# A change to a kernel

A Trainium2 kernel in raw Bass. Each change is traced through the code before it is run; then its result is given, and at the end why.

## The inputs

From the reference program:

~~~python
kernel_name = 'mk_hybrid_d1_jaxref_r8_bd9ab5'
~~~

The reference program's inputs, by name, type and shape:

~~~text
L0_attn_a_x: float32 [4, 1024, 256]
L0_attn_a_lora_start_indices: int32 [4]
L0_attn_a_Wq: float32 [256, 256]
L0_attn_a_Aq: float32 [4, 16, 256]
L0_attn_a_Bq: float32 [4, 256, 16]
L0_attn_a_Wk: float32 [256, 256]
L0_attn_a_Ak: float32 [4, 16, 256]
L0_attn_a_Bk: float32 [4, 256, 16]
L0_attn_a_Wv: float32 [256, 256]
L0_attn_a_Av: float32 [4, 16, 256]
L0_attn_a_Bv: float32 [4, 256, 16]
L0_attn_a_Wo: float32 [256, 256]
L0_attn_a_Ao: float32 [4, 16, 256]
L0_attn_a_Bo: float32 [4, 256, 16]
L0_attn_b_w_in: float32 [256, 1288]
L0_attn_b_conv_w: float32 [768, 4]
L0_attn_b_conv_b: float32 [768]
L0_attn_b_dt_bias: float32 [8]
L0_attn_b_A_log: float32 [8]
L0_attn_b_D: float32 [8]
L0_attn_b_norm_w: float32 [512]
L0_attn_b_w_out: float32 [512, 256]
L0_ffn_Wr: float32 [256, 4]
L0_ffn_br: float32 [4]
L0_ffn_Wg: float32 [4, 256, 1024]
L0_ffn_Wu: float32 [4, 256, 1024]
L0_ffn_Wd: float32 [4, 1024, 256]
~~~

## The kernel

This version passes the check below. Parts that the changes do not touch are left out, as marked.

~~~python
from contextlib import ExitStack
import numpy as np
import concourse.bass as bass
from concourse import mybir
F32 = mybir.dt.float32
F32R = mybir.dt.float32r
BF16 = mybir.dt.bfloat16
I32 = mybir.dt.int32
U32 = mybir.dt.uint32
ALU = mybir.AluOpType
ACT = mybir.ActivationFunctionType
AX = mybir.AxisListType.X
P = 128
BATCH, SEQ, D = 4, 1024, 256
DT = D // P
T = SEQ // P
NT = BATCH * T
# ... lines 18 to 21 left out
EXPERTS, FF = 4, 1024
SLOTS = NT + EXPERTS - 1
# ... lines 24 to 42 left out
class Steps:
    def __init__(self, eng, sem, base=0):
        self.eng, self.sem, self.base, self.n = eng, sem, base, 0
    def __call__(self, ins, wait=True):
        ins.then_inc(self.sem, 1)
        self.n += 1
        if wait:
            self.eng.wait_ge(self.sem, self.base + self.n)
def row_stats(nc, step, tiles, stats, mean_var, var_eps, done):
    for t, x in enumerate(tiles):
        step(nc.vector.bn_stats(stats[:, t], x), wait=t + 1 == len(tiles))
    step(nc.vector.memset(var_eps, 0.0), wait=False)
# ... lines 55 to 57 left out
def inverse_root(nc, out, x, C):
    return nc.gpsimd.tensor_tensor(out, x, C["minus_half"].to_broadcast(list(out.shape)), ALU.pow)
def attention(nc, X, C, A):
# ... lines 61 to 96 left out
    with ExitStack() as ctx:
        def sb(name, shape, dt=F32):
            return ctx.enter_context(nc.sbuf_tensor("a_" + name, shape, dt))
        def sem(name):
            return C["sems"]("a_" + name)
# ... lines 102 to 111 left out
        xn = spare[:, 7168:7680].rearrange("p (a d) -> p a d", a=2)
        xn_t = spare[:, 7680:8192].rearrange("p (a d) -> p a d", a=2)
        acc = probs[:, RING - 1, :]
        a_cat = sb("a_cat", [64, 4, D])
        w_t = sb("w_t", [P, 4, DT, D])
        b_t = sb("b_t", [64, 4, D])
        w_eff = sb("w_eff", [P, DT, 4, D])
# ... lines 119 to 133 left out
        heads_out = sb("heads_out", [P, T, D])
# ... lines 135 to 137 left out
        loaded, fixed, folded, cast, w_ready = (sem(n) for n in ("loaded", "fixed", "folded", "cast", "w_ready"))
        dve_step, wt_ps, wt_sb, sel_ready, wl_ps, wl_used = (
            sem(n) for n in ("dve_step", "wt_ps", "wt_sb", "sel_ready", "wl_ps", "wl_used"))
        xn_ready, xt_ps, xt_sb, qk_ps, rot_ready, v_copied = (
            sem(n) for n in ("xn_ready", "xt_ps", "xt_sb", "qk_ps", "rot_ready", "v_copied"))
        hi_ready, lo_ready, stack_ps, stack_sb, v_ps, again_dve = (
            sem(n) for n in ("hi_ready", "lo_ready", "stack_ps", "stack_sb", "v_ps", "again_dve"))
        score_ps, chunk_max, max_ready, again_ps, again_act = (
            sem(n) for n in ("score_ps", "chunk_max", "max_ready", "again_ps", "again_act"))
        shifted_ps, exp_done, pv_done, acc_sb, acc_t, normed = (
            sem(n) for n in ("shifted_ps", "exp_done", "pv_done", "acc_sb", "acc_t", "normed"))
        stats_ready, rstd_ready = sem("stats_ready"), sem("rstd_ready")
        ot_ps, ot_sb, proj_ps, x_added, half_turned = (
            sem(n) for n in ("ot_ps", "ot_sb", "proj_ps", "x_added", "half_turned"))
# ... lines 152 to 156 left out
        def _(sp):
            for m, name in enumerate("qkvo"):
# ... lines 159 to 163 left out
            sp.dma_start(starts_i[:], A["starts"].rearrange("(a n) -> a n", a=1).to_broadcast([64, ADAPTERS])
# ... lines 165 to 168 left out
        def _(dve):
# ... lines 170 to 188 left out
            for m in range(4):
                dve.wait_ge(wt_ps, 5 + m)
                nc.vector.tensor_copy(b_t[:, m], ps_e[0:64, m // 2, m % 2, 0:D]).then_inc(wt_sb, 1)
# ... lines 192 to 195 left out
            def choose(b):
                for m in range(4):
                    nc.vector.tensor_scalar(a_sel[:, m], a_cat[:, m], picked[:, 3, bass.ds(b, 1)], None,
                                            ALU.mult).then_inc(sel_ready, 1)
            def merge(b, m):
                dve.wait_ge(wl_ps, b * 4 + m + 1)
                nc.vector.tensor_tensor(w_eff[:, :, m, :], w_t[:, m], ps_m[:, m % 2].rearrange("p (t o) -> p t o", t=DT),
# ... lines 203 to 212 left out
            with dve.Fori(0, BATCH) as b:
                step = Steps(dve, dve_step, b * NSTEP)
                def norm(t):
                    if t >= 2:
                        dve.wait_ge(xt_ps, b * T + t - 1)
                    nc.vector.tensor_scalar(xn[:, t % 2], X[:, bass.ds(b * T + t, 1), :].rearrange("p a d -> p (a d)"),
                                            mean_var[:, bass.ds(b * T + t, 1), 0], rstd[:, bass.ds(b * T + t, 1)],
                                            ALU.subtract, ALU.mult
                                            ).then_inc(xn_ready, 1)
                def rotate(t):
# ... lines 223 to 226 left out
                    cos = rope[:, t, 0:1, :].to_broadcast([P, 2 * HEADS, DH])
# ... lines 228 to 232 left out
                    for odd in range(2):
                        last = nc.vector.tensor_tensor(
                            out[:, odd], pair[:, 1 - odd],
                            sin[:, odd:odd + 1, :].to_broadcast([P, 2 * HEADS, DH // 2]), ALU.mult)
# ... lines 237 to 244 left out
                def maxima(g, chunks, first):
                    for n, (i, u, c) in enumerate(chunks, first):
# ... lines 247 to 260 left out
                def fold(g):
# ... lines 262 to 266 left out
                    nc.vector.scalar_tensor_tensor(to[:, :, :, 33], peak[:, :, :, 0], -1.0,
                                                   to[:, :, :, 32].bitcast(F32), ALU.mult, ALU.subtract
                                                   ).then_inc(max_ready, 1)
                def collect(g):
# ... lines 271 to 273 left out
                    nc.vector.tensor_tensor(
                        heads_out[:, :, g * GROUP * DH:(g + 1) * GROUP * DH].rearrange("p t (u f) -> p t u f", f=DH),
                        at[:, :, 0:DH].rearrange("p (t u) f -> p t u f", u=GROUP),
                        recip[:].rearrange("p (t u) -> p t u", u=GROUP).unsqueeze(3).to_broadcast([P, T, GROUP, DH]),
# ... lines 278 to 299 left out
                for t in range(T):
# ... lines 301 to 303 left out
                    x = X[:, bass.ds(b * T + t, 1), :].rearrange("p a d -> p (a d)")
                    nc.vector.tensor_tensor(x, x, ps_e[:, t % 2, 0, 0:D], ALU.add).then_inc(x_added, 1)
# ... lines 306 to 309 left out
        def _(pool):
            pool.wait_ge(stats_ready, 1)
            inverse_root(nc, rstd[:], var_eps[:], C).then_inc(rstd_ready, 1)
            with pool.Fori(0, BATCH) as b:
                for t in range(T):
                    r = rot[:, t % 2].rearrange("p a (h d) -> p a h d", d=DH)
                    pool.wait_ge(hi_ready, b * T + t + 1)
                    q, k = q_tok[:, t], k_tok[:, t % 2]
                    nc.gpsimd.tensor_tensor(q[:, :, 48:64], r[:, 0], q[:, :, 0:16].bitcast(F32), ALU.subtract)
                    nc.gpsimd.tensor_tensor(k[:, :, 16:32], r[:, 1], k[:, :, 0:16].bitcast(F32), ALU.subtract
                                            ).then_inc(lo_ready, 1)
        @block.scalar
        def _(act):
            act.sem_inc(exp_done, 2)
            act.wait_ge(fixed, 4)
            with act.Fori(0, BATCH) as b:
                def turned(t):
# ... lines 327 to 329 left out
                    nc.scalar.copy(xn_t[:, t % 2], ps_e[:, 1, 0, 0:D]).then_inc(xt_sb, 1)
                def high(t):
# ... lines 332 to 336 left out
                    nc.scalar.copy(q[:, :, 0:2], r[:, 0].unsqueeze(2).to_broadcast(twice))
                    if t >= 2:
                        act.wait_ge(stack_ps, (b * T + t - 2) * 4 + 2)
                    nc.scalar.copy(k[:, :, 0:4:3], r[:, 1].unsqueeze(2).to_broadcast(twice)).then_inc(hi_ready, 1)
                def values(t):
                    act.wait_ge(v_ps, b * T + t + 1)
                    nc.scalar.copy(vals[:, t].rearrange("p (h c) -> p h c", c=17)[:, 0:HEADS, 0:DH],
                                   ps_e[:, 0, 1, 0:D].rearrange("p (h d) -> p h d", d=DH)).then_inc(v_copied, 1)
                def stack(t, n):
                    act.wait_ge(stack_ps, (b * T + t) * 4 + n + 1)
                    to = (k_st, q_st)[n // 2][:, 4 * (n % 2):4 * (n % 2) + 4, t * P:(t + 1) * P]
                    nc.scalar.copy(to, ps_a[:, n % 2].rearrange("p (c k) -> p c k", k=P)).then_inc(stack_sb, 1)
                turned(0)
                for s in range(T + 2):
# ... lines 351 to 355 left out
                    if 1 <= s <= T:
                        high(s - 1)
# ... lines 358 to 362 left out
                def again(g, n):
                    act.wait_ge(again_ps, (b * GROUPS + g) * 4 + n + 1)
                    nc.scalar.copy(q_st[:, 2 * g + n // 2, 512:1024], ps_m[:, 1, :]).then_inc(again_act, 1)
                def sums(g):
                    act.wait_ge(pv_done, (b * GROUPS + g) * T + T)
                    nc.scalar.copy(acc, ps_a[:].rearrange("p b q -> p (b q)")).then_inc(acc_sb, 1)
# ... lines 369 to 387 left out
                for t in range(T):
# ... lines 389 to 391 left out
                    nc.scalar.copy(ho_t[:, t % 2], ps_a[:, t % 2, 0:D]).then_inc(ot_sb, 1)
        @block.tensor
        def _(pe):
# ... lines 395 to 397 left out
            for m in range(4):
                for d in range(DT):
                    for o in range(2):
                        last = nc.tensor.transpose(ps_e[:, m // 2, m % 2, d * D + o * P:d * D + o * P + P],
# ... lines 402 to 411 left out
            def low_rank(b, m):
# ... lines 413 to 415 left out
                for d in range(DT):
                    last = nc.tensor.matmul(ps_m[:, m % 2, d * D:(d + 1) * D], a_sel[:, m, d * P:(d + 1) * P],
                                            b_t[:, m], start=(d == 0), stop=(d == DT - 1), skip_group_check=True)
# ... lines 419 to 421 left out
            with pe.Fori(0, BATCH) as b:
                pe.wait_ge(x_added, b * T + 1)
                pe.wait_ge(wl_used, b * 4 + 4)
                def turn(t):
                    pe.wait_ge(xn_ready, b * T + t + 1)
                    if t >= 1:
                        pe.wait_ge(xt_sb, b * T + t)
                    for d in range(DT):
                        last = nc.tensor.transpose(ps_e[:, 1, 0, d * P:(d + 1) * P],
                                                   xn[:, t % 2, d * P:(d + 1) * P], ident)
                    last.then_inc(xt_ps, 1)
# ... lines 433 to 443 left out
                def project_v(t):
# ... lines 445 to 447 left out
                    for d in range(DT):
                        last = nc.tensor.matmul(ps_e[:, 0, 1, 0:D], xn_t[:, t % 2, d * P:(d + 1) * P], w_eff[:, d, 2],
                                                start=(d == 0), stop=(d == DT - 1))
                    last.then_inc(v_ps, 1)
                def project_qk(t):
                    if t >= 2:
                        pe.wait_ge(rot_ready, b * T + t - 1)
                    for d in range(DT):
                        last = nc.tensor.matmul(qk_bank(t), xn_t[:, t % 2, d * P:(d + 1) * P],
                                                w_eff[:, d, 0:2].rearrange("p m o -> p (m o)"), start=(d == 0),
                                                stop=(d == DT - 1))
                    last.then_inc(qk_ps, 1)
                def scores(g, chunks, first):
                    for n, (i, u, c) in enumerate(chunks, first):
# ... lines 462 to 473 left out
                turn(0)
                for s in range(T + 3):
                    if s + 1 < T:
                        turn(s + 1)
# ... lines 478 to 528 left out
                        for u in range(GROUP):
                            done = nc.tensor.matmul(ps_a[32 * u:32 * u + 32, c, i0 * P - 512 * c:i1 * P - 512 * c],
                                                    vals[:, j, 17 * (g * GROUP + u):17 * (g * GROUP + u) + 32],
                                                    probs[:, (S * GROUP + u) % RING, i0 * P:i1 * P],
                                                    start=(j == 0), stop=(j == HALF * c + HALF - 1),
                                                    tile_position=(0, 32 * u))
                    if last:
                        done.then_inc(pv_done, 1)
                def turn_acc(g):
                    pe.wait_ge(acc_sb, b * GROUPS + g + 1)
                    for t in range(T):
                        last = nc.tensor.transpose(ps_a[:, t // 4, (t % 4) * P:(t % 4 + 1) * P],
                                                   acc[:, t * P:(t + 1) * P], ident)
                    last.then_inc(acc_t, 1)
                for n in range(4):
                    again(0, n)
                for S in range(GROUPS * T):
                    g, j = S // T, S % T
                    for u in range(GROUP):
                        n = j * GROUP + u
                        shifted(g, j, u)
                        if S >= 1:
                            parts = pieces((S - 1) % T)
                            if parts[u]:
                                weigh(S - 1, parts[u], not any(parts[u + 1:]))
                        if g >= 1 and n == 3:
                            turn_acc(g - 1)
                        if g + 1 < GROUPS:
                            if n == FIRST:
                                pe.wait_ge(again_dve, (b * GROUPS + g) * 2 + 2)
                                pe.wait_ge(again_act, (b * GROUPS + g) * 2 + 2)
                            scores(g + 1, falling[issued[n]:issued[n + 1]], issued[n])
                            if j == T - 1:
                                again(g + 1, u)
                weigh(GROUPS * T - 1, [(T - 1, T)], True)
                turn_acc(GROUPS - 1)
                low_rank(b + 1, 0)
                low_rank(b + 1, 1)
                pe.wait_ge(normed, b * GROUPS + GROUPS)
                def turn_out(t):
                    if t >= 2:
                        pe.wait_ge(ot_sb, b * T + t - 1)
                    for d in range(DT):
                        last = nc.tensor.transpose(ps_a[:, t % 2, d * P:(d + 1) * P], heads_out[:, t, d * P:(d + 1) * P],
                                                   ident)
                    last.then_inc(ot_ps, 1)
                turn_out(0)
                for t in range(T):
                    if t + 1 < T:
                        turn_out(t + 1)
                    pe.wait_ge(ot_sb, b * T + t + 1)
                    if t >= 2:
                        pe.wait_ge(x_added, b * T + t)
                    if t in (2, 4):
                        low_rank(b + 1, 1 + t // 2)
                    for d in range(DT):
                        last = nc.tensor.matmul(ps_e[:, t % 2, 0, 0:D], ho_t[:, t % 2, d * P:(d + 1) * P],
                                                w_eff[:, d, 3], start=(d == 0), stop=(d == DT - 1))
# ... lines 587 to 592 stand in the diff
        def sem(n):
            return C["sems"]("f_" + n)
        ps_g = ctx.enter_context(nc.psum_tensor(name + "ps_g", [P, 2, 512], F32))
        ps_u = ctx.enter_context(nc.psum_tensor(name + "ps_u", [P, 2, 512], F32))
        ps_h = ctx.enter_context(nc.psum_tensor(name + "ps_h", [P, 2, 512], F32))
# ... lines 598 to 603 stand in the diff
        stats = sb("stats", [P, NT, 6])
# ... lines 605 to 612 stand in the diff
        top_w = sb("top_w", [P, NT])
        hot = sb("hot", [P, NT, EXPERTS])
        taken = sb("taken", [P, NT])
        hot_b = sb("hot_b", [P, NT, EXPERTS], BF16)
        before_b = sb("before_b", [P, P], BF16)
        ones_b = sb("ones_b", [P, P], BF16)
        ones = sb("ones", [P, NT])
        upto = sb("upto", [P, NT, EXPERTS])
        place = sb("place", [P, NT, EXPERTS])
        over = sb("over", [P, EXPERTS, NT])
        tiles = sb("tiles", [P, EXPERTS])
        first = sb("first", [P, EXPERTS])
        slot = sb("slot", [P, NT])
        slot_i = sb("slot_i", [P, NT], U32)
        owner = sb("owner", [P, 2, SLOTS])
# ... lines 628 to 638 stand in the diff
            sem(n) for n in ("loaded", "w_loaded", "step_done", "stats_ready", "rstd_ready"))
        xn_ready, xt_ps, xt_sb, logit_ps, pair_used, shifted, exp_ready = (
            sem(n) for n in ("xn_ready", "xt_ps", "xt_sb", "logit_ps", "pair_used", "shifted", "exp_ready"))
        hot_ready, rank_ps, slot_ready, owner_ready, again_ready = (
            sem(n) for n in ("hot_ready", "rank_ps", "slot_ready", "owner_ready", "again_ready"))
        sent = [C["sems"](f"{name}sent{k}") for k in range(4)]
        fetched = [C["sems"](f"{name}fetched{k}") for k in range(4)]
        xe_loaded, xe_ps, xe_sb, gate_ps, gate_sb, up_ps, hid_ready = (
# ... lines 647 to 652 stand in the diff
        @block.sync
        def _(sp):
            sp.dma_start(w_r[:], F["Wr"].rearrange("(t p) e -> p t e", p=P)).then_inc(loaded, 16)
# ... lines 656 to 662 stand in the diff
                sp.dma_start(w_d[:, e], F["Wd"][e].rearrange("(t p) d -> p t d", p=P)).then_inc(w_loaded, 16)
            for k in range(4):
                sp.wait_ge(sent[k], 16 * (NT // 4))
            sp.sem_inc(y_stored, 16)
            sp.dma_start(xe[:], x_slots[0:P, :]).then_inc(xe_loaded, 16)
            with sp.Fori(1, SLOTS) as j:
                sp.wait_ge(xe_ps, j)
                sp.dma_start(xe[:], x_slots[bass.ds(j * P, P), :]).then_inc(xe_loaded, 16)
            sp.wait_ge(y_stored, 16 * SLOTS + 16)
        def x_tile(t):
            return X[:, bass.ds(t, 1), :].rearrange("p a d -> p (a d)")
# ... lines 674 to 680 stand in the diff
            row_stats(nc, step, [X[:, t, :] for t in range(NT)], stats, mean_var, var_eps[:], stats_ready)
            dve.wait_ge(rstd_ready, 1)
            dve.wait_ge(loaded, 32)
            def norm(t):
                if t >= 4:
                    dve.wait_ge(xt_ps, t // 2 - 1)
                nc.vector.tensor_scalar(xn[:, t % 4], X[:, t, :], mean_var[:, t, 0:1], rstd[:, t:t + 1],
                                        ALU.subtract, ALU.mult).then_inc(xn_ready, 1)
            for t in range(NT):
                norm(t)
            dve.wait_ge(logit_ps, 1)
            step(nc.vector.tensor_tensor(logits[:], ps_y[:, 0:NT * EXPERTS].rearrange("p (t e) -> p t e", e=EXPERTS),
                                         b_r[:].unsqueeze(1).to_broadcast([P, NT, EXPERTS]), ALU.add))
            def all_experts(v):
                return v.unsqueeze(2).to_broadcast([P, NT, EXPERTS])
            step(nc.vector.tensor_reduce(best[:], logits[:], AX, ALU.max))
            nc.vector.tensor_tensor(logits[:], logits[:], all_experts(best[:]), ALU.subtract).then_inc(shifted, 1)
            dve.wait_ge(shifted, 1)
            step(nc.vector.tensor_scalar(hot[:], logits[:], 0.0, None, ALU.is_equal))
            step(nc.vector.tensor_copy(taken[:], hot[:, :, 0]))
            for e in range(1, EXPERTS):
                step(nc.vector.tensor_tensor(hot[:, :, e], hot[:, :, e], taken[:], ALU.is_gt))
                step(nc.vector.tensor_tensor(taken[:], hot[:, :, e], taken[:], ALU.add))
            nc.vector.tensor_copy(hot_b[:], hot[:]).then_inc(hot_ready, 1)
            dve.wait_ge(exp_ready, 1)
            step(nc.vector.tensor_reduce(best[:], expd[:], AX, ALU.add))
            step(nc.vector.reciprocal(top_w[:], best[:]))
            dve.wait_ge(rank_ps, 1)
            totals = ps_g[:, 1, 0:P].rearrange("p (t e) -> p t e", e=EXPERTS)
            for e in range(EXPERTS):
                step(nc.vector.tensor_tensor_scan(upto[:, :, e], ones[:], totals[:, :, e], 0.0, ALU.mult, ALU.add))
            step(nc.vector.tensor_tensor(place[:], upto[:], totals, ALU.subtract))
            step(nc.vector.tensor_tensor(place[:], place[:], ps_g[:, 0, 0:P].rearrange("p (t e) -> p t e", e=EXPERTS),
                                         ALU.add))
            step(nc.vector.tensor_tensor(over[:], upto[:, NT - 1, :].unsqueeze(2).to_broadcast([P, EXPERTS, NT]),
                                         C["tile_tokens"].unsqueeze(1).to_broadcast([P, EXPERTS, NT]), ALU.is_gt))
            step(nc.vector.tensor_reduce(tiles[:], over[:], AX, ALU.add))
            step(nc.vector.memset(first[:], 0.0))
            for e in range(1, EXPERTS):
                step(nc.vector.tensor_tensor(first[:, e:e + 1], first[:, e - 1:e], tiles[:, e - 1:e], ALU.add))
            for e in range(EXPERTS):
                step(nc.vector.tensor_scalar(over[:, e, 0:1], first[:, e:e + 1], float(P), None, ALU.mult))
                step(nc.vector.tensor_scalar(place[:, :, e], place[:, :, e], over[:, e, 0:1], None, ALU.add))
            step(nc.vector.tensor_tensor(place[:], place[:], hot[:], ALU.mult))
            step(nc.vector.tensor_reduce(slot[:], place[:], AX, ALU.add))
            nc.vector.tensor_copy(slot_i[:], slot[:]).then_inc(slot_ready, 1)
            step(nc.vector.tensor_scalar(owner[:, 0, :], C["slot_no"], first[:, 1:2], None, ALU.is_ge))
            for e in range(2, EXPERTS):
                step(nc.vector.tensor_scalar(owner[:, 1, :], C["slot_no"], first[:, e:e + 1], None, ALU.is_ge))
                step(nc.vector.tensor_tensor(owner[:, 0, :], owner[:, 0, :], owner[:, 1, :], ALU.add))
            nc.vector.tensor_copy(owner_i[:], owner[:, 0, :]).then_inc(owner_ready, 1)
            for t in range(NT):
                if t >= 4:
# ... lines 734 to 742 stand in the diff
                nc.vector.tensor_tensor(hid[:], gate[:], ps_u[:].rearrange("p b f -> p (b f)"), ALU.mult
                                        ).then_inc(hid_ready, 1)
            def hidden(j):
                dve.wait_ge(ht_ps, j + 1)
                nc.vector.tensor_copy(hid_t[:, 0:512], ps_h[:, 0]).then_inc(ht_lo, 1)
            take(0)
            with dve.Fori(0, SLOTS - 1) as j:
                combine(j)
                take(j + 1)
                hidden(j)
            combine(SLOTS - 1)
            hidden(SLOTS - 1)
            for t in range(NT):
                dve.wait_ge(fetched[t % 4], 16 * (t // 4 + 1))
                nc.vector.scalar_tensor_tensor(X[:, t, :], y_tok[:, t % 4], top_w[:, t:t + 1], X[:, t, :], ALU.mult,
                                               ALU.add).then_inc(added, 1)
            dve.wait_ge(added, NT)
        @block.gpsimd
        def _(pool):
            pool.wait_ge(stats_ready, 1)
            inverse_root(nc, rstd[:], var_eps[:], C).then_inc(rstd_ready, 1)
            pool.wait_ge(zeroed, 17)
            pool.wait_ge(slot_ready, 1)
            for t in range(NT):
                pool.wait_ge(again_ready, t + 1)
                nc.gpsimd.indirect_dma_start(
                    out=x_slots, out_offset=bass.IndirectOffsetOnAxis(ap=slot_i[:, t:t + 1], axis=0),
                    in_=xn[:, t % 4], in_offset=None).then_inc(sent[t % 4], 16)
            pool.wait_ge(y_stored, 16 * SLOTS + 16)
            for t in range(NT):
                if t >= 4:
                    pool.wait_ge(added, t - 3)
                nc.gpsimd.indirect_dma_start(
                    out=y_tok[:, t % 4], out_offset=None, in_=y_slots,
                    in_offset=bass.IndirectOffsetOnAxis(ap=slot_i[:, t:t + 1], axis=0)).then_inc(fetched[t % 4], 16)
            for k in range(4):
                pool.wait_ge(fetched[k], 16 * (NT // 4))
        @block.scalar
        def _(act):
            for k in range(NT // 2):
                act.wait_ge(xt_ps, k + 1)
                if k >= 2:
                    act.wait_ge(pair_used, k - 1)
# ... lines 786 to 791 stand in the diff
            def hidden(j):
                act.wait_ge(ht_ps, j + 1)
                nc.scalar.copy(hid_t[:, 512:1024], ps_h[:, 1]).then_inc(ht_hi, 1)
            def result(j):
                act.wait_ge(y_ps, j + 1)
                act.wait_ge(y_stored, j * 16 + 16)
# ... lines 798 to 811 stand in the diff
            ident = C["ident"]
            def turn_pair(k):
                pe.wait_ge(xn_ready, 2 * k + 2)
                if k >= 2:
                    pe.wait_ge(xt_sb, k - 1)
                for n in range(2 * DT):
                    last = nc.tensor.transpose(ps_u[:, k % 2, n * P:(n + 1) * P],
                                               xn[:, 2 * (k % 2) + n // DT, (n % DT) * P:(n % DT + 1) * P], ident)
                last.then_inc(xt_ps, 1)
            def route(k):
                pe.wait_ge(xt_sb, k + 1)
                for n in range(2 * DT):
                    t, d = 2 * k + n // DT, n % DT
                    last = nc.tensor.matmul(ps_y[:, t * EXPERTS:(t + 1) * EXPERTS], xn_t[:, k % 2, n * P:(n + 1) * P],
                                            w_r[:, d], start=(d == 0), stop=(d == DT - 1))
                last.then_inc(logit_ps if k == NT // 2 - 1 else pair_used, 1)
            turn_pair(0)
            for k in range(NT // 2):
                if k + 1 < NT // 2:
                    turn_pair(k + 1)
                route(k)
            pe.wait_ge(hot_ready, 1)
            oh = hot_b[:].rearrange("p t e -> p (t e)")
            nc.tensor.matmul(ps_g[:, 0, 0:P], before_b[:], oh, start=True, stop=True)
# ... lines 836 to 843 stand in the diff
            def up(j, e):
# ... lines 845 to 855 stand in the diff
                pe.wait_ge(ht_hi, j + 1)
                for f in range(FT):
                    last = nc.tensor.matmul(ps_y[:, 0:D], hid_t[:, f * P:(f + 1) * P],
                                            w_d[:, bass.ds(e, 1), f].rearrange("p a d -> p (a d)"), start=(f == 0),
                                            stop=(f == FT - 1))
                last.then_inc(y_ps, 1)
            def turn_hidden(j):
                pe.wait_ge(hid_ready, j + 1)
                for f in range(FT):
                    last = nc.tensor.transpose(ps_h[:, f // 4, (f % 4) * P:(f % 4 + 1) * P], hid[:, f * P:(f + 1) * P],
                                               ident)
# ... lines 867 to 873 stand in the diff
            with pe.Fori(1, SLOTS - 1) as j:
                up(j, expert_of(j))
                down(j - 1, expert_of(j - 1))
                turn(j + 1)
                turn_hidden(j)
            up(SLOTS - 1, expert_of(SLOTS - 1))
            down(SLOTS - 2, expert_of(SLOTS - 2))
            turn_hidden(SLOTS - 1)
            down(SLOTS - 1, expert_of(SLOTS - 1))
            pe.wait_ge(y_sb, SLOTS)
def mamba(nc, X, C, M):
    ZT = INNER // P
    with ExitStack() as ctx:
        def sb(n, shape, dt=F32):
            return ctx.enter_context(nc.sbuf_tensor("m_" + n, shape, dt))
        def sem(n):
            return C["sems"]("m_" + n)
        def ps(n, banks=1):
            return ctx.enter_context(nc.psum_tensor("m_ps_" + n, [P, banks, 512], F32))
        ps_r, ps_t, ps_b, ps_y, ps_o, ps_s, ps_z = ps("r", 2), ps("t"), ps("b"), ps("y"), ps("o"), ps("s"), ps("z")
        w_in = sb("w_in", [P, DT, IN_PROJ])
        w_out = sb("w_out", [P, ZT, D])
        norm_w = sb("norm_w", [P, ZT])
        conv_w = sb("conv_w", [P, CT, TAPS])
        conv_b = sb("conv_b", [P, CT])
        dt_bias = sb("dt_bias", [P, MHEADS])
        a_neg = sb("a_neg", [P, 2, MHEADS])
        skip = sb("skip", [P, MHEADS])
        ident_b = sb("ident_b", [P, P], BF16)
        neg_b = sb("neg_b", [P, P], BF16)
        ones = sb("ones", [P, P])
        stats = sb("stats", [P, NT, 6])
        mean_var = sb("mean_var", [P, NT, 2])
        var_eps = sb("var_eps", [P, NT])
        rstd = sb("rstd", [P, NT])
        xn = sb("xn", [P, 2, D])
        xn_t = sb("xn_t", [P, DT, SEQ])
        pre = sb("pre", [P, 2, SEQ + TAPS - 1])
        conv = sb("conv", [P, 2, SEQ])
        xbc = sb("xbc", [P, CT, SEQ])
        z_act = sb("z_act", [P, T, INNER])
        dtv = sb("dtv", [P, 6, T, MHEADS])
        dt = sb("dt", [P, T, MHEADS])
        dta = sb("dta", [P, T, MHEADS])
        acs = sb("acs", [P, 2, T, MHEADS])
        neg_acs = sb("neg_acs", [P, T, MHEADS])
        e_acs = sb("e_acs", [P, T, MHEADS])
        e_rest = sb("e_rest", [P, T, MHEADS])
        e_all = sb("e_all", [P, T, MHEADS])
        decay = sb("decay", [P, MHEADS, P])
        mix = sb("mix", [P, MHEADS, P])
        b_tok = sb("b_tok", [P, P])
        xdt = sb("xdt", [P, MHEADS, HDIM])
        xskip = sb("xskip", [P, 2, MHEADS, HDIM])
        xds = sb("xds", [P, MHEADS, HDIM])
        state = sb("state", [P, MHEADS, HDIM])
        y = sb("y", [P, 2, MHEADS, HDIM])
        y_t = sb("y_t", [P, INNER])
# ... lines 932 to 935 left out
        loaded, fixed, step_done, act_fixed, stats_ready, rstd_ready, stats_step = (
            sem(n) for n in ("loaded", "fixed", "step_done", "act_fixed", "stats_ready", "rstd_ready", "stats_step"))
        xn_ready, xn_added, xt_ps, xt_sb, conv_ps, pre_ready, conv_ready, xbc_ready = (
            sem(n) for n in ("xn_ready", "xn_added", "xt_ps", "xt_sb", "conv_ps", "pre_ready", "conv_ready", "xbc_ready"))
        z_ps, z_ready, dt_ps, dt_step, dt_exp, dta_ready, sums_ps, sums_ready, exps_ready = (
            sem(n) for n in ("z_ps", "z_ready", "dt_ps", "dt_step", "dt_exp", "dta_ready", "sums_ps", "sums_ready",
                             "exps_ready"))
        turned_ps, gram_ps, decay_ps, b_ready, decay_ready, mix_ready, xdt_ready, xds_ready = (
            sem(n) for n in ("turned_ps", "gram_ps", "decay_ps", "b_ready", "decay_ready", "mix_ready", "xdt_ready",
                             "xds_ready"))
        diag_ps, off_ps, state_ps, state_ready, y_sum, gate_step, y_ready, sq_ready, mean_ready, rms_ready = (
            sem(n) for n in ("diag_ps", "off_ps", "state_ps", "state_ready", "y_sum", "gate_step", "y_ready",
                             "sq_ready", "mean_ready", "rms_ready"))
        yt_ps, yt_sb, out_ps, x_added, off_used = (sem(n) for n in ("yt_ps", "yt_sb", "out_ps", "x_added", "off_used"))
        block = ctx.enter_context(nc.Block())
        def spread(v):
            return v.rearrange("(a h) -> a h", a=1).to_broadcast([P, MHEADS])
        @block.sync
        def _(sp):
# ... lines 955 to 962 left out
            sp.dma_start(skip[:], spread(M["D"])).then_inc(loaded, 16)
            sp.wait_ge(loaded, 16 * 8)
        def heads(v):
            return v.unsqueeze(2).to_broadcast([P, MHEADS, HDIM])
        def by_head(v):
            return v.rearrange("p (h f) -> p h f", h=MHEADS)
        def x_tile(b, t):
            return X[:, bass.ds(b * T + t, 1), :].rearrange("p a d -> p (a d)")
# ... lines 971 to 973 left out
        def _(dve):
# ... lines 975 to 980 left out
            step(nc.vector.memset(ones[:], 1.0))
# ... lines 982 to 989 left out
            with dve.Fori(0, BATCH) as b:
                step = Steps(dve, step_done, b * NSTEP)
                for t in range(T):
# ... lines 993 to 995 left out
                    nc.vector.tensor_scalar(xn[:, t % 2], x_tile(b, t), mean_var[:, bass.ds(b * T + t, 1), 0],
                                            rstd[:, bass.ds(b * T + t, 1)], ALU.subtract, ALU.mult
# ... lines 998 to 1011 left out
                step(nc.vector.tensor_tensor(v, ps_b[:, 0, 0:T * MHEADS].rearrange("p (t h) -> p t h", h=MHEADS),
                                             dt_bias[:].unsqueeze(1).to_broadcast([P, T, MHEADS]), ALU.add))
# ... lines 1014 to 1018 left out
                step(nc.vector.tensor_tensor(r, e, r, ALU.subtract))
# ... lines 1020 to 1024 left out
                nc.vector.tensor_tensor(dta[:], dt[:], a_neg[:, 1].unsqueeze(1).to_broadcast([P, T, MHEADS]), ALU.mult
# ... lines 1026 to 1031 left out
                nc.vector.tensor_tensor(acs[:, 1], two[:, 1], acs[:, 0], ALU.subtract).then_inc(sums_ready, 1)
# ... lines 1033 to 1035 left out
                def front(t):
# ... lines 1037 to 1045 left out
                    for k in range(2):
                        dve.wait_ge(decay_ready, 2 * N + k + 1)
                        nc.vector.tensor_tensor(mix[:, 4 * k:4 * k + 4], decay[:, 4 * k:4 * k + 4],
                                                ps_b[:, 0, 0:P].unsqueeze(1).to_broadcast([P, 4, P]), ALU.mult
# ... lines 1050 to 1069 left out
                def last(t):
# ... lines 1071 to 1074 left out
                    nc.vector.scalar_tensor_tensor(x_tile(b, t), ps_z[:, 0, 0:D], rms[:], x_tile(b, t), ALU.mult,
# ... lines 1076 to 1092 left out
        def _(pool):
            pool.wait_ge(stats_ready, 1)
            inverse_root(nc, rstd[:], var_eps[:], C).then_inc(rstd_ready, 1)
            with pool.Fori(0, BATCH) as b:
                for t in range(T):
                    pool.wait_ge(xn_ready, b * T + t + 1)
                    nc.gpsimd.tensor_tensor(x_tile(b, t), x_tile(b, t), xn[:, t % 2], ALU.add).then_inc(xn_added, 1)
# ... lines 1100 to 1126 left out
        def _(act):
# ... lines 1128 to 1130 left out
            with act.Fori(0, BATCH) as b:
                for t in range(T):
                    act.wait_ge(xt_ps, b * T + t + 1)
                    nc.scalar.copy(xn_t[:, :, t * P:(t + 1) * P],
                                   (ps_z, ps_s)[t % 2][:, 0, 0:D].rearrange("p (d k) -> p d k", d=DT)
# ... lines 1136 to 1140 left out
                def channels(n):
                    c = ORDER[n]
                    for k, bank in enumerate((ps_y, ps_o)):
# ... lines 1144 to 1147 left out
                        nc.scalar.copy(pre[:, n % 2, 3 + 512 * k:3 + 512 * (k + 1)], bank[:, 0])
                        nc.scalar.activation(conv[:, n % 2, 512 * k:512 * (k + 1)], bank[:, 0], ACT.Identity,
                                             scale=conv_w[:, c, 3:4], bias=conv_b[:, c:c + 1]).then_inc(pre_ready, 1)
                def channels_act(n):
                    act.wait_ge(conv_ready, b * CT + n + 1)
                    nc.scalar.activation(xbc[:, ORDER[n]], conv[:, n % 2], ACT.Silu).then_inc(xbc_ready, 1)
                def gates(t):
                    act.wait_ge(z_ps, b * T + t + 1)
                    nc.scalar.activation(z_act[:, t], ps_r[:, t % 2], ACT.Silu).then_inc(z_ready, 1)
# ... lines 1157 to 1183 left out
                def keys(t):
# ... lines 1185 to 1188 left out
                    nc.scalar.copy(b_tok[:], ps_b[:, 0, P:2 * P]).then_inc(b_ready, 1)
# ... lines 1190 to 1196 left out
                def turned(t):
# ... lines 1198 to 1201 left out
                    nc.scalar.copy(y_t[:], ps_y[:, 0]).then_inc(yt_sb, 1)
# ... lines 1203 to 1215 left out
        def _(pe):
# ... lines 1217 to 1219 left out
            with pe.Fori(0, BATCH) as b:
                pe.wait_ge(x_added, b * T + 1)
                for t in range(T):
# ... lines 1223 to 1225 left out
                    for d in range(DT):
                        last = nc.tensor.transpose((ps_z, ps_s)[t % 2][:, 0, d * P:(d + 1) * P],
                                                   xn[:, t % 2, d * P:(d + 1) * P], ident)
                    last.then_inc(xt_ps, 1)
                pe.wait_ge(xt_sb, b * T + T)
                for t in range(T):
                    for d in range(DT):
                        last = nc.tensor.matmul(ps_b[:, 0, t * MHEADS:(t + 1) * MHEADS], xn_t[:, d, t * P:(t + 1) * P],
                                                w_in[:, d, INNER + CONV:], start=(d == 0), stop=(d == DT - 1))
                last.then_inc(dt_ps, 1)
                for n, c in enumerate(ORDER):
                    for k, bank in enumerate((ps_y, ps_o)):
                        if n >= 1:
                            pe.wait_ge(pre_ready, b * 2 * CT + 2 * n + k - 1)
                        for d in range(DT):
                            last = nc.tensor.matmul(bank[:, 0], w_in[:, d, INNER + c * P:INNER + (c + 1) * P],
                                                    xn_t[:, d, 512 * k:512 * (k + 1)], start=(d == 0),
                                                    stop=(d == DT - 1))
                        last.then_inc(conv_ps, 1)
                    for t in Z_TILES[n]:
                        if t >= 2:
                            pe.wait_ge(z_ready, b * T + t - 1)
                        for d in range(DT):
                            last = nc.tensor.matmul(ps_r[:, t % 2], xn_t[:, d, t * P:(t + 1) * P], w_in[:, d, 0:INNER],
                                                    start=(d == 0), stop=(d == DT - 1))
                        last.then_inc(z_ps, 1)
                    if n == 0:
# ... lines 1253 to 1255 left out
                        nc.tensor.matmul(ps_t[:, 0, T * MHEADS:2 * T * MHEADS], ones[:], flat, start=True, stop=True
# ... lines 1257 to 1273 left out
                def decays(t):
                    N = b * T + t
                    for k in range(2):
                        if t >= 1:
                            pe.wait_ge(decay_ready, 2 * N + k - 1)
                        for h in range(4 * k, 4 * k + 4):
                            nc.tensor.matmul(ps_r[:, k, (h % 4) * P:(h % 4 + 1) * P],
                                             dta[:, t, h:h + 1].to_broadcast([P, P]), C["upto"], start=(h % 4 == 0),
                                             stop=False, skip_group_check=True)
                        nc.tensor.matmul(ps_r[:, k].rearrange("p (h l) -> p h l", l=P), ident_b[:],
                                         neg_b[:].unsqueeze(1).to_broadcast([P, 4, P]), start=False, stop=True,
# ... lines 1285 to 1300 left out
                def output(t):
# ... lines 1302 to 1304 left out
                    for k in range(ZT):
                        last = nc.tensor.matmul(ps_z[:, 0, 0:D], y_t[:, k * P:(k + 1) * P], w_out[:, k], start=(k == 0),
# ... lines 1307 to 1337 left out
def constants():
# ... lines 1339 to 1350 left out
    table[:, 5 * P + 1:5 * P + 1 + SLOTS] = np.arange(SLOTS)
    table[:, 5 * P + 1 + SLOTS:5 * P + 1 + SLOTS + NT] = P * np.arange(NT)
    table[:, CONSTS - 1] = -0.5
    return {"const_table": table, "const_rope": rope}
CONSTS = 5 * P + 1 + SLOTS + NT + 1
def program(nc, I, out, phases):
    with ExitStack() as ctx:
        X = ctx.enter_context(nc.sbuf_tensor("x_res", [P, NT, D], F32))
        table = ctx.enter_context(nc.sbuf_tensor("table", [P, CONSTS], F32))
        C = {
# ... lines 1361 to 1366 left out
            "slot_no": table[:, 5 * P + 1:5 * P + 1 + SLOTS],
            "tile_tokens": table[:, 5 * P + 1 + SLOTS:CONSTS - 1],
# ... lines 1369 to 1392 left out
def phase_ffn(which):
    def phase(nc, X, C, I):
        C["sems"].clear("f_")
        F = {k: I["L0_ffn_" + k] for k in ("Wr", "br", "Wg", "Wu", "Wd")}
        F["x_slots"] = nc.dram_tensor(which + "x_slots", (SLOTS * P, D), F32, kind="Internal").ap()
        F["y_slots"] = nc.dram_tensor(which + "y_slots", (SLOTS * P, D), F32, kind="Internal").ap()
        routed_ffn(nc, X, C, F, which)
    return phase
def phase_mamba(nc, X, C, I):
    mamba(nc, X, C, {k: I["L0_attn_b_" + k]
                     for k in ("w_in", "conv_w", "conv_b", "dt_bias", "A_log", "D", "norm_w", "w_out")})
PHASES = [phase_attention, phase_ffn("g1_"), phase_mamba, phase_ffn("g2_")]
def kernel(**inputs):
# ... lines 1406 to 1409 left out
    I = {k: nc.dram_tensor(k, a.shape, mybir.dt.from_np(a.dtype), kind="ExternalInput").ap()
         for k, a in arrays.items()}
    out = nc.dram_tensor("out", (BATCH, SEQ, D), F32, kind="ExternalOutput").ap()
    program(nc, I, out, PHASES)
    return run_bass_kernel_spmd(nc, [arrays], core_ids=[0]).results[0]["out"]
~~~

## The check

Each version is built for the chip and then run in the instruction-level simulator with its race detector on. The run must end, and the outputs must be finite and agree with the reference within bounds. A version can fail by a data race, a semaphore race, a deadlock, NaN or inf, wrong values, a read of memory that it has not written, or a refusal by the build. The simulator fills memory that was never written with NaN and refuses most reads of bytes that still belong to an earlier tile.

## Change 1, to the kernel above

~~~diff
--- before.py
+++ after.py
@@ -587,6 +587,7 @@
                     last.then_inc(proj_ps, 1)
 def routed_ffn(nc, X, C, F, name):
     FT = FF // P
+    SPLIT = 3 * 512
     with ExitStack() as ctx:
         def sb(n, shape, dt=F32):
             return ctx.enter_context(nc.sbuf_tensor(name + n, shape, dt))
@@ -598,6 +599,7 @@
         ps_x = ctx.enter_context(nc.psum_tensor(name + "ps_x", [P, 512], F32))
         ps_y = ctx.enter_context(nc.psum_tensor(name + "ps_y", [P, 512], F32))
         w_gu = sb("w_gu", [P, EXPERTS, DT, 2, FF])
+        w_hi = sb("w_hi", [P, EXPERTS, DT, SPLIT], F32R)
         w_d = sb("w_d", [P, EXPERTS, FT, D])
         w_r = sb("w_r", [P, DT, EXPERTS])
         b_r = sb("b_r", [P, EXPERTS])
@@ -605,8 +607,6 @@
         mean_var = sb("mean_var", [P, NT, 2])
         var_eps = sb("var_eps", [P, NT])
         rstd = sb("rstd", [P, NT])
-        xn = sb("xn", [P, 4, D])
-        xn_t = sb("xn_t", [P, 2, 2 * D])
         logits = sb("logits", [P, NT, EXPERTS])
         best = sb("best", [P, NT])
         expd = sb("expd", [P, NT, EXPERTS])
@@ -628,11 +628,15 @@
         owner_i = sb("owner_i", [P, SLOTS], I32)
         xe = sb("xe", [P, D])
         xe_t = sb("xe_t", [P, D])
+        xe_hi = sb("xe_hi", [P, D], F32R)
+        xe_lo = sb("xe_lo", [P, D], F32R)
         gate = sb("gate", [P, FF])
         hid = sb("hid", [P, FF])
         hid_t = sb("hid_t", [P, FF])
         y = sb("y", [P, D])
-        y_tok = sb("y_tok", [P, 4, D])
+        xn = hid[:].rearrange("p (a d) -> p a d", a=4)
+        xn_t = hid_t[:].rearrange("p (a d) -> p a d", a=2)
+        y_tok = gate[:].rearrange("p (a d) -> p a d", a=4)
         warm = sb("warm", [P, 1])
         warmed = sem("warmed")
         loaded, w_loaded, step_done, stats_ready, rstd_ready = (
@@ -647,6 +651,9 @@
             sem(n) for n in ("xe_loaded", "xe_ps", "xe_sb", "gate_ps", "gate_sb", "up_ps", "hid_ready"))
         ht_ps, ht_lo, ht_hi, y_ps, y_sb, y_stored, added, zeroed = (
             sem(n) for n in ("ht_ps", "ht_lo", "ht_hi", "y_ps", "y_sb", "y_stored", "added", "zeroed"))
+        hi_ready, split, xe_split, xe_copied = (sem(n) for n in ("hi_ready", "split", "xe_split", "xe_copied"))
+        def split_columns(e):
+            return w_gu[:, e].rearrange("p t k f -> p t (k f)")[:, :, 0:SPLIT]
         x_slots, y_slots = F["x_slots"], F["y_slots"]
         W_LOADS = 3 * EXPERTS
         block = ctx.enter_context(nc.Block())
@@ -656,7 +663,7 @@
             sp.dma_start(b_r[:], F["br"].rearrange("(a e) -> a e", a=1).to_broadcast([P, EXPERTS])).then_inc(loaded, 16)
             sp.wait_ge(zeroed, 1)
             sp.dma_start(x_slots.rearrange("(t p) d -> p t d", p=P),
-                         gate[:, 0:D].unsqueeze(1).to_broadcast([P, SLOTS, D])).then_inc(zeroed, 16)
+                         y[:].unsqueeze(1).to_broadcast([P, SLOTS, D])).then_inc(zeroed, 16)
             for e in range(EXPERTS):
                 for k, w in enumerate(("Wg", "Wu")):
                     sp.dma_start(w_gu[:, e, :, k], F[w][e].rearrange("(t p) f -> p t f", p=P)).then_inc(w_loaded, 16)
@@ -674,7 +681,7 @@
         @block.vector
         def _(dve):
             step = Steps(dve, step_done)
-            nc.vector.memset(gate[:], 0.0).then_inc(zeroed, 1)
+            nc.vector.memset(y[:], 0.0).then_inc(zeroed, 1)
             step(nc.vector.memset(ones_b[:], 1.0))
             step(nc.vector.memset(ones[:], 1.0))
             step(nc.vector.tensor_copy(before_b[:], C["before"]))
@@ -734,9 +741,17 @@
                     dve.wait_ge(sent[t % 4], 16 * (t // 4))
                 nc.vector.tensor_scalar(xn[:, t % 4], X[:, t, :], mean_var[:, t, 0:1], rstd[:, t:t + 1],
                                         ALU.subtract, ALU.mult).then_inc(again_ready, 1)
+                if t % (NT // EXPERTS) == 3:
+                    e = t // (NT // EXPERTS)
+                    dve.wait_ge(hi_ready, e + 1)
+                    nc.vector.tensor_tensor(split_columns(e).bitcast(F32R), split_columns(e), w_hi[:, e].bitcast(F32),
+                                            ALU.subtract).then_inc(split, 1)
             def take(j):
                 dve.wait_ge(xe_ps, j + 1)
-                nc.vector.tensor_copy(xe_t[:], ps_x[:, 0:D]).then_inc(xe_sb, 1)
+                nc.vector.tensor_copy(xe_hi[:], ps_x[:, 0:D]).then_inc(xe_sb, 1)
+                dve.wait_ge(xe_sb, j + 1)
+                nc.vector.tensor_tensor(xe_lo[:], ps_x[:, 0:D], xe_hi[:].bitcast(F32), ALU.subtract
+                                        ).then_inc(xe_split, 1)
             def combine(j):
                 dve.wait_ge(up_ps, j + 1)
                 dve.wait_ge(gate_sb, j + 1)
@@ -786,6 +801,12 @@
                 nc.scalar.copy(xn_t[:, k % 2], ps_u[:, k % 2]).then_inc(xt_sb, 1)
             act.wait_ge(shifted, 1)
             nc.scalar.activation(expd[:], logits[:], ACT.Exp).then_inc(exp_ready, 1)
+            for e in range(EXPERTS):
+                act.wait_ge(w_loaded, 16 * W_LOADS)
+                nc.scalar.copy(w_hi[:, e], split_columns(e)).then_inc(hi_ready, 1)
+            def take(j):
+                act.wait_ge(xe_split, j + 1)
+                nc.scalar.copy(xe_t[:], ps_x[:, 0:D]).then_inc(xe_copied, 1)
             def activate(j):
                 act.wait_ge(gate_ps, j + 1)
                 nc.scalar.activation(gate[:], ps_g[:].rearrange("p b f -> p (b f)"), ACT.Silu).then_inc(gate_sb, 1)
@@ -798,14 +819,21 @@
                 nc.scalar.copy(y[:], ps_y[:, 0:D]).then_inc(y_sb, 1)
                 act.wait_ge(y_sb, j + 1)
                 act.dma_start(y_slots[bass.ds(j * P, P), :], y[:]).then_inc(y_stored, 16)
+            take(0)
             activate(0)
+            take(1)
             hidden(0)
-            with act.Fori(1, SLOTS) as j:
+            with act.Fori(1, SLOTS - 1) as j:
                 nc.scalar.activation(warm[:], ones[:, 0:1], ACT.Silu).then_inc(warmed, 1)
                 act.wait_ge(warmed, j)
                 activate(j)
                 result(j - 1)
+                take(j + 1)
                 hidden(j)
+            nc.scalar.activation(warm[:], ones[:, 0:1], ACT.Silu).then_inc(warmed, 1)
+            activate(SLOTS - 1)
+            result(SLOTS - 2)
+            hidden(SLOTS - 1)
             result(SLOTS - 1)
         @block.tensor
         def _(pe):
@@ -836,8 +864,11 @@
             nc.tensor.matmul(ps_g[:, 1, 0:P], ones_b[:], oh, start=True, stop=True).then_inc(rank_ps, 1)
             pe.wait_ge(owner_ready, 1)
             pe.wait_ge(w_loaded, 16 * W_LOADS)
-            def turn(j):
+            pe.wait_ge(split, EXPERTS)
+            def turn(j, turned_before=True):
                 pe.wait_ge(xe_loaded, j * 16 + 16)
+                if turned_before:
+                    pe.wait_ge(xe_copied, j)
                 for d in range(DT):
                     last = nc.tensor.transpose(ps_x[:, d * P:(d + 1) * P], xe[:, d * P:(d + 1) * P], ident)
                 last.then_inc(xe_ps, 1)
@@ -845,11 +876,21 @@
                 pe.wait_ge(xe_sb, j + 1)
                 for k, ps, done in ((0, ps_g, gate_ps), (1, ps_u, up_ps)):
                     for c in range(FF // 512):
-                        for d in range(DT):
-                            last = nc.tensor.matmul(
-                                ps[:, c], xe_t[:, d * P:(d + 1) * P],
-                                w_gu[:, bass.ds(e, 1), d, k, c * 512:(c + 1) * 512].rearrange("p a f -> p (a f)"),
-                                start=(d == 0), stop=(d == DT - 1))
+                        col = k * FF + c * 512
+                        native = w_gu[:, bass.ds(e, 1), :, k, c * 512:(c + 1) * 512]
+                        if col < SPLIT:
+                            high = w_hi[:, bass.ds(e, 1), :, col:col + 512]
+                            terms = [(xe_hi, high), (xe_hi, native.bitcast(F32R)), (xe_lo, high)]
+                        else:
+                            pe.wait_ge(xe_copied, j + 1)
+                            terms = [(xe_t, native)]
+                        for n, (x, w) in enumerate(terms):
+                            if x is xe_lo and col == 0:
+                                pe.wait_ge(xe_split, j + 1)
+                            for d in range(DT):
+                                last = nc.tensor.matmul(ps[:, c], x[:, d * P:(d + 1) * P],
+                                                        w[:, :, d].rearrange("p a f -> p (a f)"),
+                                                        start=(n == d == 0), stop=(n == len(terms) - 1 and d == DT - 1))
                     last.then_inc(done, 1)
             def down(j, e):
                 pe.wait_ge(ht_lo, j + 1)
@@ -867,7 +908,7 @@
                 last.then_inc(ht_ps, 1)
             def expert_of(j):
                 return pe.value_load(owner_i[0:1, bass.ds(j, 1)], min_val=0, max_val=EXPERTS - 1)
-            turn(0)
+            turn(0, False)
             up(0, expert_of(0))
             turn(1)
             turn_hidden(0)
~~~

### Trace

1. Hunks in order.
 - `SPLIT = 1536`.
 - `w_hi` [P,4,2,1536] F32R is added; private `xn`, `xn_t`, `y_tok` are dropped and become views of `hid`, `hid_t`, `gate`.
 - `xe_hi` and `xe_lo` (F32R) and the semaphores `hi_ready`, `split`, `xe_split`, `xe_copied` are added, with the helper `split_columns`.
 - The zero source moves from `gate` to `y`.
 - DVE subtracts `w_hi` from `w_gu` in place at four values of t, and its `take` writes `xe_hi` and `xe_lo`.
 - ACT fills `w_hi`, gains `take` writing `xe_t`, and its loop ends one trip earlier with a peeled tail.
 - PE waits on `split`; `turn` waits on `xe_copied`; `up` issues three F32R terms below column 1536 and plain F32 above.

2. Space per partition.
 - Large: `w_gu` 65536, `w_hi` 49152, `w_d` 32768, `X` 32768, giving 180224. `table` is 709*4 = 2836.
 - Small tensors up to `owner_i`: about 6388. `xe`, `xe_t`, `xe_hi`, `xe_lo`: 4096. `gate`, `hid`, `hid_t`: 12288. `y` and `warm`: 1028.
 - Total is about 206860 bytes. The Trainium skill's SBUF page gives about 208 KiB usable, 212992 bytes, so about 6 KiB stay free. With 12288 bytes of private `xn`, `xn_t`, `y_tok` it would not fit. PSUM stays at 2+2+2+1+1 = 8 banks.

3. `xn` over `hid`. Does `combine(0)` overwrite `hid` while a scatter still reads it? SP waits `sent[k]` >= 128 for all four k before loading `xe`. PE waits `xe_loaded` >= 16, and DVE waits `up_ps` >= 1 in `combine(0)`. The chain covers all 32 scatters. `xn_t` over `hid_t`: its readers are `route` matmuls, earlier on PE than `turn_hidden(0)`, whose `ht_ps` gates both writers. Closed.

4. `y_tok` over `gate`. The gather writes after `y_stored` >= 16*35+16. The store of result 34 follows `y_ps` 35, which follows `down(34)` and `turn_hidden(34)`, which waited `hid_ready` 35 from `combine(34)`, the last reader of `gate`. Closed.

5. `y` as zero source: memset raises `zeroed` to 1, SP waits 1 and the DMA brings 17. Pool waits 17 before the first scatter, so `sent` and then `y_ps` 1 come after it, and only then does `result(0)` write `y`. `y[:]` is [P,256], the same shape as `gate[:, 0:D]`. Closed.

6. Weight split. `t % 8 == 3` gives t = 3, 11, 19, 27 and e = 0..3. ACT waits `w_loaded` >= 192 (12 loads of 16), copies `split_columns(e)` to `w_hi[:, e]`, and raises `hi_ready` to e+1. DVE then subtracts; both shapes are [P,2,1536]. The in-place output has the input's pattern. `.bitcast(F32)` on `w_hi` keeps size 4.
 - Cycle? SP issues the weight loads before waiting on `sent`, and the copies need only `shifted` and loads. DVE at t=3 is released without pool. PE waits `split` >= 4, reached at t=27. No cycle, and PE reads no column before its subtraction.

7. Columns against terms. k=0,c=0: col 0; k=0,c=1: col 512; k=1,c=0: col 1024; k=1,c=1: col 1536. The first three have `w_hi` columns; the last is whole F32 in `w_gu`. `split_columns` flattens (k f), so its column 1024+x is Wu column x, agreeing with `col = k * FF + c * 512`. The sum is hi*hi + hi*lo + lo*hi; only lo*lo is missing, which is tiny. `start=(n == d == 0)` is true once per bank, and each c owns a bank. Operands pair F32R with F32R, or F32 with F32. Slices are [P,1,2,512], then [P,1,512], then [P,512].
 - Could the build object that `w_gu`, first filled by an F32 DMA, is read through an F32R bitcast? The last writer of those columns is DVE with an F32R output. The Trainium skill does not say how producers are judged, so some doubt stays.

8. `take` on DVE and ACT, slot 0. `turn(0, False)` waits `xe_loaded` 16 and raises `xe_ps` to 1. DVE writes `xe_hi`, `xe_sb` = 1, waits for it, and writes `xe_lo`, `xe_split` = 1. The self-wait orders the read of `xe_hi`, as the vector page requires for a same-engine read after write. One PSUM input only. ACT waits `xe_split` 1 and then reads `ps_x`, so the engines never meet in that bank. `xe_copied` = 1, and `turn(1)` waits for it before overwriting `ps_x`.

9. First trips for deadlock. PE `up(0)` needs `xe_sb` 1, `xe_split` 1, `xe_copied` 1, all available. ACT `activate(0)` follows `gate_ps` 1. DVE `combine(0)` follows `up_ps` 1 and `gate_sb` 1. PE `turn(1)` gives `xe_ps` 2; DVE `take(1)` gives `xe_split` 2; ACT `take(1)` gives `xe_copied` 2. `turn_hidden(0)` gives `ht_ps` 1, and both `hidden(0)` run.
 - j=1: `up(1)` has `xe_sb` 2 and `xe_copied` 2; ACT `activate(1)`; PE `down(0)` gives `y_ps` 1, so `result(0)` proceeds. PE `turn(2)` waits `xe_copied` 2, met. DVE `combine(1)`, `take(2)`; ACT `take(2)` waits `xe_split` 3, met. The cycle repeats.

10. Middle and end. At j=17, ACT `take(18)` waits `xe_split` 19, raised after `combine(17)`, which waited `up_ps` 18. So `up(17)` has finished with `xe_t`, `xe_hi` and `xe_lo` before each is rewritten. ACT's last loop trip is j=33 with `take(34)`. PE's last `turn(34)` waits `xe_copied` 34; `up(34)` waits 35. ACT takes number 0, 1, 2..34 = 35. The tail runs `activate(34)`, `result(33)`, `hidden(34)`, `result(34)`, matching PE.

11. `up(j)` rewrites `ps_g` and `ps_u`. `xe_sb` j+1 is raised after `combine(j-1)`, which waited `gate_sb` j and read `ps_u`. `combine(j-1)`'s completion is not itself waited by DVE, but the Vector engine is strict FIFO and later `turn_hidden(j-1)` on PE waited `hid_ready` j. Closed.

12. Tail `warm`: the peeled activation has no wait on `warmed`. Its predecessor's write was waited at j=33, nobody reads `warm`, and `warmed` has no further wait in the phase. The next clear of the `f_` names comes in a later phase; ACT is strict FIFO and PE's final `wait_ge(y_sb, SLOTS)` covers a later ACT copy. Closed as far as printed.

13. Semaphore count: 41 for attention, about 47 for mamba, about 45 for the shared `f_` names and 16 for `sent`/`fetched`, under the 256 on the core, of which some are reserved.

14. Weighing. No race, cycle, unwritten read or lost term was found. The remaining doubt is a build objection to the F32R view of `w_gu` or to space. The riskiest new access is PE overwriting `ps_x` after two readers, closed by `pe.wait_ge(xe_copied, j)`. The forecast is a pass.

Verdict before the run: it passes the check (chance of passing: 77 in 100).

### Result

The version passed the check.

## Why change 1 passed

A near version failed with a semaphore race:

~~~text
SemaphoreRace: Activation (I-5983) waits for semaphore $144 f_w_loaded >= 48, which can be met by SP (I-5248) (incremented it to 16), SP (I-5249) (incremented it to 32), SP (I-5250) (incremented it to 48) and also by SP (I-5257) (incremented it to 160), SP (I-5258) (incremented it to 176), SP (I-5259) (incremented it to 192): on hardware the wait may pass after either.
~~~

From that version to this one:

~~~diff
--- before.py
+++ after.py
@@ -803,5 +803,5 @@
             nc.scalar.activation(expd[:], logits[:], ACT.Exp).then_inc(exp_ready, 1)
             for e in range(EXPERTS):
-                act.wait_ge(w_loaded, 16 * 3 * (e + 1))
+                act.wait_ge(w_loaded, 16 * W_LOADS)
                 nc.scalar.copy(w_hi[:, e], split_columns(e)).then_inc(hi_ready, 1)
             def take(j):
~~~

The place most easily broken is the new ACT copy `nc.scalar.copy(w_hi[:, e], split_columns(e))`, which reads weights that twelve SP DMAs deliver on one shared semaphore.

It holds by `act.wait_ge(w_loaded, 16 * W_LOADS)`. `W_LOADS = 3 * EXPERTS` is 12, and 192 is the sum of all increments, so only completion of every load can meet it.

The near version waited for `16 * 3 * (e + 1)`, which is 48 at e = 0. The message says `>= 48` can be met by I-5248 to I-5250, and also by I-5257 to I-5259 (up to 192). The first three are likely expert 0's `Wg`, `Wu` and `Wd`. With no order among the loads, 48 does not say whose bytes have landed.

The rule is in the message, and the Trainium skill's DMA page supports it: loads through one queue need not complete in order, and an early completion of one DMA can fill another's count on a shared semaphore.

DVE's in-place subtraction follows `hi_ready`, and PE follows `split`, so the full count protects them too. The kernel before the change had only PE's wait on `w_loaded`, already at the full total.

On a chip. No chip run of this version is shown, and a pass in the simulator leaves that open.

The trace in hindsight. The forecast was right. Step 6 decided it, with "ACT waits `w_loaded` >= 192 (12 loads of 16)", but it never says why a smaller count would fail. Step 1 leaves this wait out, and step 14 calls `ps_x` the riskiest access instead.

Step 13 is false in "about 45 for the shared `f_` names": the printed tuples give 5+7+5+7+8+4, plus `warmed`, which is 37. The total stays under the 256 on the core, of which some are reserved.

The space sum in step 2 recounts to 206860 bytes. The pass settles step 14's doubt about space and step 7's doubt about the F32R view of `w_gu`, as far as the build goes. Step 12 rests in part on unprinted semaphore-clearing code.

To carry over. When a change adds a consumer of data loaded by several DMAs that share one semaphore, check that each increment its wait does not count is ordered after the wait or after the increments that the wait counts; otherwise a partial count does not name which load has landed.
